# A change to a kernel

A Trainium2 kernel in raw Bass. Each change is traced through the code before it is run; then its result is given, and at the end why.

## The inputs

From the reference program:

~~~python
kernel_name = 'mk_seq_postln_d1_jaxref_r4_00a8a4'
_drawn_inputs = setup_inputs
def setup_inputs(seed: int=0):
    np.random.seed(seed)
    _w = jnp.asarray
    def _L0_attn_setup():
        import jax, jax.numpy as jnp
        import numpy as np
        import math
        D_MODEL = 1024
        NUM_HEADS = 32
        NUM_KV_HEADS = 8
        HEAD_DIM = D_MODEL // NUM_HEADS
        GROUP = NUM_HEADS // NUM_KV_HEADS
        SEQ_LEN = 512
        BATCH = 2
        ROPE_THETA = 10000.0
        def apply_rope(x, start_pos=0):
            b, h, s, hd = x.shape
            inv_freq = 1.0 / ROPE_THETA ** (jnp.arange(0, hd, 2, dtype=jnp.float32) / hd)
            pos = jnp.arange(start_pos, start_pos + s, dtype=jnp.float32)
            ang = pos[:, None] * inv_freq[None, :]
            cos = jnp.cos(ang).astype(x.dtype)
            sin = jnp.sin(ang).astype(x.dtype)
            xr = x[..., 0::2]
            xi = x[..., 1::2]
            out_r = xr * cos - xi * sin
            out_i = xr * sin + xi * cos
            return jnp.stack([out_r, out_i], axis=-1).reshape(b, h, s, hd)
        key = jax.random.key(seed)
        ks = jax.random.split(key, 5)
        qkv_dim = HEAD_DIM * (NUM_HEADS + 2 * NUM_KV_HEADS)
        scale = 1.0 / math.sqrt(D_MODEL)
        return {'x': jax.random.normal(ks[0], (BATCH, SEQ_LEN, D_MODEL), jnp.float32), 'w_qkv': jax.random.normal(ks[1], (qkv_dim, D_MODEL), jnp.float32) * scale, 'b_qkv': jax.random.normal(ks[2], (qkv_dim,), jnp.float32) * 0.01, 'w_o': jax.random.normal(ks[3], (D_MODEL, D_MODEL), jnp.float32) * scale, 'b_o': jax.random.normal(ks[4], (D_MODEL,), jnp.float32) * 0.01}
    _L0_attn_in = _L0_attn_setup()
    def _L0_ffn_setup():
        import jax, jax.numpy as jnp
        import numpy as np
        B, L, H, Dh, M = (4, 512, 16, 64, 256)
        D = H * Dh
        key = jax.random.key(seed)
        kx, ku, kd, kp = jax.random.split(key, 4)
        x = jax.random.normal(kx, (B, L, D), dtype=jnp.float32)
        up = jax.random.normal(ku, (H, Dh, M), dtype=jnp.float32)
        down = jax.random.normal(kd, (H, M, Dh), dtype=jnp.float32)
        perm = jax.random.permutation(kp, D)
        return {'x': x, 'up': up, 'down': down, 'perm': perm}
    _L0_ffn_in = _L0_ffn_setup()
    _d = {'L0_attn_x': _L0_attn_in['x'], 'L0_attn_w_qkv': _L0_attn_in['w_qkv'], 'L0_attn_b_qkv': _L0_attn_in['b_qkv'], 'L0_attn_w_o': _L0_attn_in['w_o'], 'L0_attn_b_o': _L0_attn_in['b_o'], 'L0_ffn_up': _L0_ffn_in['up'], 'L0_ffn_down': _L0_ffn_in['down'], 'L0_ffn_perm': _L0_ffn_in['perm']}
    _x0 = _d['L0_attn_x']
    _d['L0_attn_x'] = jax.random.normal(jax.random.fold_in(jax.random.key(seed), 1), (2, 2048, 1024), dtype=_x0.dtype)
    del _x0
    return _d
def setup_inputs(seed=0):
    import zlib
    import numpy as np
    out = dict(_drawn_inputs(seed))
    spreads = {}
    factors = {'L0_attn_b_qkv': 4.73, 'L0_attn_b_o': 5.895}
    for name, (base, spread) in spreads.items():
        noise = np.random.default_rng([zlib.crc32(name.encode()), seed]).standard_normal(out[name].shape)
        drawn = base * np.exp(spread * noise) if base else spread * noise
        out[name] = jnp.asarray(drawn.astype(out[name].dtype))
    for name, factor in factors.items():
        out[name] = (out[name] * factor).astype(out[name].dtype)
    return out
~~~

## The kernel

This version passes the check below. Parts that the changes do not touch are left out, as marked.

~~~python
from contextlib import ExitStack
import concourse.bass as bass
import numpy as np
from concourse import mybir
from concourse.alu_op_type import AluOpType as ALU
F32 = mybir.dt.float32
F32R = mybir.dt.float32r
I32 = mybir.dt.int32
U32 = mybir.dt.uint32
ACT = mybir.ActivationFunctionType
AX = mybir.AxisListType
P = 128
B, S, D = 2, 2048, 1024
T = B * S
H, KV, HD = 32, 8, 32
HALF = HD // 2
CH = 512
NCH = T // CH
CPB = S // CH
KT = D // P
NKV = KV * HD
QK_PAIRS = (H + KV) * HALF // P
HPT = P // HALF
EPS = 1e-5
LOWEST = -3.0e38
FH, FD, FM = 16, 64, 256
DMA = 16
def ds(start, size):
    return bass.ds(start, size)
def wait_apart(eng, sem, value, passed):
    eng.wait_ge(sem, value)
    eng.sem_inc(passed, 1)
def project(nc, x_chunks, wqkvT, bias_qk, bias_v, cos, sin, qk_halves, v_keys):
    with ExitStack() as ctx:
        def sb(name, shape, dt):
            return ctx.enter_context(nc.sbuf_tensor(name, shape, dt))
        def sem(name):
            return ctx.enter_context(nc.semaphore(name))
        NW = 2 * QK_PAIRS * P + NKV
        WC = 2 * P
        NB = NW // WC
        w_hi = sb("w_hi", [P, KT, NW], F32R)
        w_lo = sb("w_lo", [P, KT, NW], F32R)
# ... lines 44 to 54 left out
        ps_qk = ctx.enter_context(nc.psum_tensor("ps_qk", [P, 2, 2, CH], F32))
        ps_v = ctx.enter_context(nc.psum_tensor("ps_v", [P, 2, CH], F32))
        bias_in = sem("bias_in")
# ... lines 58 to 60 left out
        x_loaded = sem("x_loaded")
# ... lines 62 to 81 left out
            def load_x(c):
                sp.dma_start(x_in[:, :, :], x_chunks[ds(c, 1)].rearrange("c (k p) t -> p (c k) t", p=P)).then_inc(x_loaded, DMA)
# ... lines 84 to 208 left out
        def _(pe):
            pe.sem_inc(v_ready, 2)
            for it in range(ITER):
                for u in range(2):
                    c = it * 2 + u
                    pe.wait_ge(x_split, c + 1)
                    for j in range(QK_PAIRS):
# ... lines 216 to 218 left out
                        for part in range(2):
                            cols = slice((2 * j + part) * P, (2 * j + part + 1) * P)
                            terms = [(w, x, k) for k in range(KT) for w, x in ((w_hi, x_hi), (w_hi, x_lo), (w_lo, x_hi))]
                            for i, (w, x, k) in enumerate(terms):
                                ins = pe.matmul(ps_qk[:, j % 2 if u == 0 else (j + QK_PAIRS) % 2, part, :], w[:, k, cols], x[:, u, k, :],
# ... lines 224 to 226 left out
                    for t in range(CH // P):
# ... lines 228 to 231 left out
                        for i, (w, x, k) in enumerate(terms):
                            ins = pe.matmul(ps_v[:, t // 2, (t % 2) * NKV:(t % 2 + 1) * NKV],
                                            x[:, u, k, t * P:(t + 1) * P], w[:, k, cols],
                                            start=(i == 0), stop=(i == len(terms) - 1))
                        if t % 2 == 1:
                            ins.then_inc(v_ready, 1)
QT = S // P
NQ = B * KV
GRP = H // KV
STEPS = [(c, kt) for c in range(CPB) for kt in range((c + 1) * CH // P)]
NSTEP = len(STEPS)
TOTAL = NQ * NSTEP
CHUNK_END = [STEPS.index((c, (c + 1) * CH // P - 1)) + 1 for c in range(CPB)]
ROWS = 3 * HD
RING = 5
# ... lines 247 to 252 stand in the diff
MAXIMA = [(j, t, g) for c in range(CPB) for t in range(c * TPC, (c + 1) * TPC) for j in range(GRP) for g in range(c + 1)]
NMAX = len(MAXIMA)
def sequence():
    units, due = [], []
    for p in range(NQ):
        for n, one in enumerate(MAXIMA):
# ... lines 259 to 264 left out
UNITS = sequence()
# ... lines 266 to 280 left out
for turn in range(NSTEP):
    BESIDE.append(BESIDE[-1] + columns_beside((turn + LEAD) % NSTEP))
def units_before(x):
    p, turn = divmod(x + LEAD, NSTEP)
    if p >= NQ:
        return len(UNITS)
# ... lines 287 to 293 stand in the diff
def step_of_rows(p, c):
    n = UNITS.index((p, ("rows", c)))
    return next((x for x in range(TOTAL) if FIRST[x] <= n < FIRST[x + 1]), -1)
def place(x):
    p, step = divmod(x, NSTEP)
# ... lines 299 to 303 left out
def invert(dve, sums, parts, done):
    dve.reciprocal(sums, sums).then_inc(done, 1)
    for i in range(3):
        dve.wait_ge(done, 2 * i + 1)
        dve.tensor_copy(parts[:, i, :], sums).then_inc(done, 1)
# ... lines 309 to 315 stand in the diff
        def sem(name):
            return ctx.enter_context(nc.semaphore(name))
# ... lines 318 to 320 left out
        probs = sb("probs", [P, RING, GRP, CH], F32)
# ... lines 322 to 325 left out
        ident = sb("ident", [P, P], F32)
        causal = sb("causal", [P, CH], F32)
        scratch = sb("scratch", [P, MB, CH], F32)
        part_max = sb("part_max", [P, GRP, QT, CPB], F32)
        neg_max = sb("neg_max", [P, GRP, TPC], F32)
# ... lines 331 to 338 stand in the diff
        ps_m = ctx.enter_context(nc.psum_tensor("ps_m", [P, MB, CH], F32))
        causal_ready = sem("causal_ready")
        ones_ready = sem("ones_ready")
        ident_in = sem("ident_in")
        q_loaded = [sem(f"q_loaded{c}") for c in range(CPB)]
        kv_loaded = [sem(f"kv_loaded{i}") for i in range(2)]
# ... lines 345 to 359 left out
        dve_passed = sem("dve_passed")
        block = ctx.enter_context(nc.Block())
# ... lines 362 to 373 stand in the diff
            p, step = divmod(x, NSTEP)
            return p * NDIAG + sum(kt * P >= c * CH for c, kt in STEPS[:step + 1])
        @block.sync
        def _(sp):
            def load_q(p, c):
                b, g = divmod(p, KV)
                heads = qk_halves[b, g * GRP:(g + 1) * GRP, :, :, c * CH:(c + 1) * CH]
                sp.dma_start(q_st[0:HD, c, :, :].bitcast(F32), heads[:, 0:2].rearrange("h v i t -> (v i) h t")).then_inc(q_loaded[c], DMA)
                sp.dma_start(q_st[HD:ROWS, c, :, :].bitcast(F32), heads.rearrange("h v i t -> (v i) h t")).then_inc(q_loaded[c], DMA)
            def load_kv(p):
                b, g = divmod(p, KV)
                head = qk_halves[b, g + H].rearrange("v i t -> (v i) t")
                sp.dma_start(k_st[0:2 * HD, p % 2, :].bitcast(F32), head).then_inc(kv_loaded[p % 2], DMA)
                sp.dma_start(k_st[2 * HD:ROWS, p % 2, :].bitcast(F32), head[0:HD, :]).then_inc(kv_loaded[p % 2], DMA)
                sp.dma_start(v_st[:, p % 2, :, :], v_keys[b, g]).then_inc(kv_loaded[p % 2], DMA)
            def load_rows(p, c):
                sp.wait_ge(m_used, UNITS.index((p, ("rows", c))) + 1 + MB)
# ... lines 391 to 393 left out
            def store_o(x):
# ... lines 395 to 398 left out
                sp.dma_start(att_o[b, g * GRP:(g + 1) * GRP, :, c * CH:(c + 1) * CH].rearrange("h d t -> (h d) t"),
                             o_sb[:, n % 2, :]).then_inc(o_stored[n % 2], DMA)
            def store_l(x):
                p, c, _, _ = place(x)
                b, g = divmod(p, KV)
# ... lines 404 to 413 stand in the diff
                if step_of_rows(0, c) < 0:
                    load_rows(0, c)
            rows_at = {step_of_rows(q, c): (q, c) for q in range(NQ) for c in range(CPB) if step_of_rows(q, c) >= 0}
            for x in range(TOTAL + SUM_LAG + 1):
                p, step = divmod(x, NSTEP)
                if x < TOTAL and step == 2 and p + 1 < NQ:
                    if p:
                        sp.wait_ge(pv_done, p * NSTEP)
                    load_kv(p + 1)
                if ends_chunk(x - 1) and (x - 1) // NSTEP + 1 < NQ:
                    sp.wait_ge(s_ready, GRP * x)
                    load_q((x - 1) // NSTEP + 1, place(x - 1)[1])
                if x - 1 in rows_at:
                    load_rows(*rows_at[x - 1])
                if ends_chunk(x - LAG - 1):
# ... lines 429 to 434 stand in the diff
                    sp.dma_start(sums[:, :], att_l[0].rearrange("h (q t) -> (h q) t", t=CH)).then_inc(sums_in, DMA)
                if x == TOTAL - 6:
                    sp.wait_ge(inverted, INVERSE_STEPS)
                    sp.dma_start(inv_parts[0].rearrange("a h (q t) -> (h q) a t", t=CH), parts[:, :, :].bitcast(F32)).then_inc(inverses_out, DMA)
            for i in range(2):
# ... lines 440 to 450 stand in the diff
                    act.wait_ge(pv_done, x - RING + 1)
                    act.wait_ge(added, 2 * ((x - RING) // 2 + 1))
                for j in range(GRP):
                    n = x * GRP + j
                    act.wait_ge(s_ready, n + 1)
                    act.activation(probs[:, x % RING, j, off:CH], ps_s[:, n % SB, off:CH], ACT.Exp,
                                   scale=HD ** -0.5).then_inc(exp_done, 1)
            def copy_o(x):
# ... lines 459 to 462 left out
                act.activation(o_sb[:, n % 2, :], ps_o[:, :], ACT.Copy).then_inc(o_copied, 1)
            def copy_l(x):
# ... lines 465 to 468 left out
                act.activation(l_sb[:, n % 2, :], ps_l[:, :], ACT.Copy).then_inc(l_copied, 1)
            for x in range(TOTAL + SUM_LAG):
                if x < TOTAL:
                    exps(x)
                if ends_chunk(x - LAG):
# ... lines 474 to 479 stand in the diff
            pool.wait_ge(causal_ready, 1)
# ... lines 481 to 492 stand in the diff
                diagonal = probs[:, x % RING, :, off:off + P]
# ... lines 494 to 516 left out
        def _(dve):
# ... lines 518 to 536 left out
            def rows(n):
# ... lines 538 to 545 left out
                dve.tensor_tensor(max_rows[:, 1, :], turned, max_rows[:, 0, :].bitcast(F32), ALU.subtract).then_inc(m_used, 1)
            def maxima(ns):
                for n in ns:
# ... lines 549 to 563 stand in the diff
                p, one = UNITS[n]
# ... lines 565 to 570 stand in the diff
                else:
                    j, t, g = one
                    c = t // TPC
                    if (j, t % TPC, g) == (0, 0, 0):
                        pe.wait_ge(q_loaded[c], (p + 1) * Q_LOADS * DMA)
                        if c == 0:
                            pe.wait_ge(kv_loaded[p % 2], (p // 2 + 1) * KV_LOADS * DMA)
# ... lines 578 to 589 left out
            def values(x):
# ... lines 591 to 596 left out
                for j in range(GRP):
                    ins = pe.matmul(ps_o[j * HD:(j + 1) * HD, off:CH], v_st[:, p % 2, kt, :], probs[:, x % RING, j, off:CH],
                                    start=(kt == 0), stop=ends_chunk(x), skip_group_check=True)
                ins.then_inc(pv_done, 1)
            def pair_sums(x):
# ... lines 602 to 606 left out
                for j in range(GRP):
# ... lines 608 to 626 stand in the diff
                for j in range(GRP if x < TOTAL else 0):
# ... lines 628 to 636 left out
PIECE = 2
NPIECE = KT // PIECE
class Norm:
    def __init__(self, nc, ctx, ones, number, added, ahead, width):
        def sem(name):
            return ctx.enter_context(nc.semaphore(f"{name}_{number}"))
        self.ones, self.added, self.ahead, self.width = ones, added, ahead, width
        self.adds = KT // width - 1
        self.squares = ctx.enter_context(nc.sbuf_tensor(f"norm_squares_{number}", [P, KT, CH], F32))
        self.total = ctx.enter_context(nc.sbuf_tensor(f"norm_total_{number}", [P, 2, width, CH], F32))
        self.root = ctx.enter_context(nc.sbuf_tensor(f"norm_root_{number}", [P, CH], F32))
        self.eps = ctx.enter_context(nc.sbuf_tensor(f"norm_eps_{number}", [P, 1], F32))
        self.psum = ctx.enter_context(nc.psum_tensor(f"norm_psum_{number}", [P, 2, CH], F32))
# ... lines 650 to 654 left out
        self.scaled = sem("norm_scaled")
# ... lines 656 to 659 left out
    def add(self, pool, n, i, part, src):
        total = self.total[:, i, :, :]
        before = n * self.adds + part - 1
# ... lines 663 to 669 left out
    def pool_z(self, pool, n, z, parts):
        for part in parts:
            pool.wait_ge(self.added, n * KT + (part + 1) * self.width + self.ahead)
            self.add(pool, n, 0, part, z)
# ... lines 674 to 677 left out
    def pe(self, pe, n, i):
        pe.wait_ge(self.tallied[i], (n + 1) * self.adds)
        for k in range(self.width):
            ins = pe.matmul(self.psum[:, i, :], self.ones, self.total[:, i, k, :], start=(k == 0), stop=(k == self.width - 1))
        ins.then_inc(self.summed, 1)
    def pe_squares(self, pe, n):
        pe.wait_ge(self.scaled, n * (NPIECE + 1) + 1)
        for tile in range(KT):
            pe.wait_ge(self.squared, n * NPIECE + tile // PIECE + 1)
            ins = pe.matmul(self.psum[:, 1, :], self.ones, self.squares[:, tile, :], start=(tile == 0), stop=(tile == KT - 1))
        ins.then_inc(self.summed, 1)
    def piece(self, z, i):
        return z[:, i * PIECE:(i + 1) * PIECE, :]
# ... lines 691 to 702 left out
    def dve_invert(self, dve, n):
        dve.wait_ge(self.rooted, n + 1)
        dve.reciprocal(self.psum[:, 1, :], self.root[:, :]).then_inc(self.scaled, 1)
        dve.wait_ge(self.scaled, n * (NPIECE + 1) + 2)
    def dve_scale(self, dve, z, i):
        dve.tensor_tensor(self.piece(z, i), self.psum[:, 1, :].unsqueeze(1).to_broadcast([P, PIECE, CH]), self.piece(z, i),
                          ALU.mult).then_inc(self.scaled, 1)
    def scaled_at(self, n, i):
        return n * (NPIECE + 1) + i + 3
def chunks(eng, chunk, slots, before, after):
# ... lines 713 to 715 left out
    for it in range((NCH - before - after) // slots):
        for u in range(slots):
            chunk(it * slots + u + before, (u + before) % slots, before, True)
# ... lines 719 to 725 stand in the diff
        def sem(name):
            return ctx.enter_context(nc.semaphore(name))
# ... lines 728 to 732 left out
        a_hi = sb("a_hi", [P, KT, CH], F32R)
# ... lines 734 to 740 stand in the diff
        const_ready = sem("const_ready3")
        index_in = sem("index_in3")
        bias_in = sem("bias_in3")
# ... lines 744 to 746 left out
        first_in = [sem(f"first_in{k}") for k in range(KT)]
        att_loaded = sem("att_loaded")
        inv_loaded = [sem(f"inv_loaded{i}") for i in range(2)]
        heads_loaded = sem("heads_loaded")
# ... lines 751 to 757 stand in the diff
        a_used = sem("a_used")
        tile_ready = sem("tile_ready3")
# ... lines 760 to 765 stand in the diff
        @block.sync
        def _(sp):
            def att_source(c, tiles):
                return att_o[ds(c // CPB, 1), tiles.start * P // HD:tiles.stop * P // HD, :, ds((c % CPB) * CH, CH)] \
# ... lines 770 to 772 left out
            def load_inv(c):
                if c >= 2:
# ... lines 775 to 792 stand in the diff
                    load_att(c + 1)
                    if c + 1 == CPB:
                        sp.wait_ge(inverses_out, DMA)
                    load_inv(c + 1)
# ... lines 797 to 807 stand in the diff
            act.activation(heads_of[:, :, :], heads_in[:, :, :], ACT.Copy).then_inc(heads_ready, 1)
            def chunk(c, slot, past, more):
                for k in range(KT):
                    act.wait_ge(divided, c * KT + k + 1)
                    act.wait_ge(a_used, c * KT + k + 1)
                    act.activation(a_hi[:, k, :], att[:, k, :], ACT.Copy).then_inc(a_hi_done, 1)
                if past:
                    behind = z[:, (slot - 1) % ZS, :, :]
                    for i in range(NPIECE):
                        norm.act_square(act, c - 1, behind, i)
                    norm.act_root(act, c - 1)
            chunks(act, chunk, ZS, 1, 1)
            behind = z[:, (NCH - 1) % ZS, :, :]
            for i in range(NPIECE):
                norm.act_square(act, NCH - 1, behind, i)
# ... lines 823 to 856 stand in the diff
            norm.start_dve(dve)
            def divide(c, tiles):
                for k in tiles:
                    if c == 0:
                        dve.wait_ge(first_in[k], DMA)
                    elif k == 0:
                        dve.wait_ge(att_loaded, c * DMA)
                    dve.wait_ge(inv_spread, c * KT + k + 1)
# ... lines 865 to 871 stand in the diff
                    dve.wait_ge(tile_ready, c * (KT - 1) + m + 1)
                dve.scalar_tensor_tensor(out=z_of[:, m, :], in0=ps[:, m % 4, :], scalar=bo[:, m:m + 1],
                                         in1=z_of[:, m, :], op0=ALU.add, op1=ALU.add).then_inc(tile_used, 1)
            def scale(n, z_of):
                norm.dve_invert(dve, n)
                for i in range(NPIECE):
                    norm.dve_scale(dve, z_of, i)
            divide(0, range(KT))
            def cut(c):
                for k in range(KT):
                    dve.wait_ge(a_hi_done, c * KT + k + 1)
                    dve.tensor_tensor(a_lo[:, k, :], att[:, k, :], a_hi[:, k, :].bitcast(F32), ALU.subtract).then_inc(a_split, 1)
            def chunk(c, slot, past, more):
                behind = z[:, (slot - 1) % ZS, :, :]
                if not past:
# ... lines 887 to 893 stand in the diff
                        norm.dve_centre(dve, c - 1, behind)
                    if more and 1 <= m < 5:
                        divide(c + 1, (2 * m - 2, 2 * m - 1))
                    if past and m == 3:
                        scale(c - 1, behind)
                if more:
# ... lines 900 to 902 left out
            behind = z[:, (NCH - 1) % ZS, :, :]
# ... lines 904 to 907 left out
        def _(pe):
# ... lines 909 to 920 left out
            def chunk(c, slot, past, more):
                for m in range(KT):
                    pe.wait_ge(tile_used, c * KT + m + 1)
                    for k in range(KT):
                        if m == 0:
                            pe.wait_ge(a_split, c * KT + k + 1)
                        for i, (w, a) in enumerate(((w_hi, a_hi), (w_hi, a_lo), (w_lo, a_hi))):
                            ins = pe.matmul(ps[:, m % 4, :], w[:, k, m * P:(m + 1) * P], a[:, k, :],
# ... lines 929 to 942 left out
def feed(nc, x1, perm, up, down, out):
    with ExitStack() as ctx:
        def sb(name, shape, dt):
            return ctx.enter_context(nc.sbuf_tensor(name, shape, dt))
        def sem(name):
            return ctx.enter_context(nc.semaphore(name))
        MT = FM // P
        XS = 4
        x = sb("x4", [P, XS, KT, CH], F32)
        t_hi = sb("t_hi", [P, 2, KT, CH], F32R)
        t_lo = sb("t_lo", [P, 2, KT, CH], F32R)
        up_hi = sb("up_hi", [P, KT, FM], F32R)
# ... lines 955 to 961 stand in the diff
        const_ready = sem("const_ready4")
        index_in = sem("index_in4")
# ... lines 964 to 967 left out
        x_loaded = [sem(f"x_loaded4_{i}") for i in range(XS)]
# ... lines 969 to 971 left out
        gelu_done = sem("gelu_done")
        down_ready = sem("down_ready")
# ... lines 974 to 980 stand in the diff
        block = ctx.enter_context(nc.Block())
        out_rows = out.rearrange("c d t -> (c d) t")
        @block.sync
# ... lines 984 to 999 stand in the diff
            act.activation(up_hi[:, :, :], up_in[:, :, :], ACT.Copy).then_inc(up_hi_done, 1)
            def upper(c, pieces):
                for i in pieces:
                    act.wait_ge(x_loaded[c % XS], (c // XS * NPIECE + NPIECE) * DMA)
                    act.activation(norm.piece(t_hi[:, c % 2, :, :], i), norm.piece(x[:, c % XS, :, :], i), ACT.Copy).then_inc(t_hi_done, 1)
# ... lines 1005 to 1010 left out
            for c in range(NCH):
                behind = x[:, (c - 1) % XS, :, :]
# ... lines 1013 to 1024 left out
            for i in range(NPIECE):
                norm.act_square(act, NCH - 1, x[:, (NCH - 1) % XS, :, :], i)
            norm.act_root(act, NCH - 1)
        @block.gpsimd
        def _(pool):
# ... lines 1030 to 1048 stand in the diff
                if c >= 2:
# ... lines 1050 to 1062 stand in the diff
            norm.start_dve(dve)
            dve.wait_ge(up_hi_done, 1)
            dve.tensor_tensor(up_lo[:, :, :], up_in[:, :, :], up_hi[:, :, :].bitcast(F32), ALU.subtract).then_inc(up_split, 1)
            def lower(c, pieces):
                for i in pieces:
                    dve.wait_ge(t_hi_done, c * NPIECE + i + 1)
                    dve.tensor_tensor(norm.piece(t_lo[:, c % 2, :, :], i), norm.piece(x[:, c % XS, :, :], i),
                                      norm.piece(t_hi[:, c % 2, :, :], i).bitcast(F32), ALU.subtract).then_inc(t_split, 1)
            def add_tile(c, i):
                dve.wait_ge(down_ready, c * KT + i + 1)
                dve.tensor_tensor(x[:, c % XS, i, :], ps_d[:, i % 2, :], x[:, c % XS, i, :], ALU.add).then_inc(z_added, 1)
# ... lines 1074 to 1077 left out
            for c in range(NCH):
                behind = x[:, (c - 1) % XS, :, :]
# ... lines 1080 to 1096 left out
            behind = x[:, (NCH - 1) % XS, :, :]
# ... lines 1098 to 1102 left out
        def _(pe):
            norm.start_pe(pe)
            def up_pair(c, i):
                if i % PIECE == 0:
                    pe.wait_ge(t_split, c * NPIECE + i // PIECE + 1)
                for m in range(MT):
# ... lines 1109 to 1111 left out
                    for n, (w, t) in enumerate(terms):
                        for half in range(2):
                            part = slice(half * FD, (half + 1) * FD)
                            ins = pe.matmul(ps_u[:, m, half, :], w[part, i, m * P:(m + 1) * P], t[part, c % 2, i, :],
                                            start=(n == 0), stop=(n == len(terms) - 1), skip_group_check=True)
                    ins.then_inc(up_ready, 1)
            def down_pair(c, i):
                pe.wait_ge(gelu_done, (c * KT + i + 1) * MT)
                pe.wait_ge(z_added, c * KT + i + 1)
                for m in range(MT):
                    for half in range(2):
                        ins = pe.matmul(ps_d[half * FD:(half + 1) * FD, i % 2, :], w_dn[:, 2 * i + half, m, :], act_out[:, i % 2, m, half, :],
# ... lines 1124 to 1143 left out
def build(nc, arrays, phases=4):
    def given(name):
        a = arrays[name]
        return nc.dram_tensor(name, a.shape, mybir.dt.from_np(a.dtype), kind="ExternalInput").ap()
    def kept(name, shape):
        return nc.dram_tensor(name, shape, F32, kind="Internal").ap()
    g = {name: given(name) for name in arrays}
    out = nc.dram_tensor("out_0_dram", [NCH, D, CH], F32, kind="ExternalOutput").ap()
    qk_halves = kept("qk_halves", [B, H + KV, 4, HALF, S])
    v_keys = kept("v_keys", [B, KV, P, S // P, HD])
# ... lines 1154 to 1168 stand in the diff
    c = np.ascontiguousarray
    rows = np.arange((H + KV) * HD).reshape(QK_PAIRS, HPT, HALF, 2).transpose(0, 3, 1, 2).reshape(-1)
    perm = np.asarray(L0_ffn_perm)
    order = np.concatenate([rows, np.arange((H + KV) * HD, (H + 2 * KV) * HD)])
    inv_freq = np.float32(1.0) / np.power(np.float32(10000.0), np.arange(0, HD, 2, dtype=np.float32) / np.float32(HD))
    angle = np.arange(S, dtype=np.float32)[None, :] * inv_freq[:, None]
    return {
        "x_chunks": c(np.asarray(L0_attn_x).reshape(NCH, CH, D).transpose(0, 2, 1)),
# ... lines 1177 to 1187 stand in the diff
        "spread": c(np.tile(np.repeat(np.eye(H, dtype=np.float32), HD, axis=1).reshape(1, H, KT, P), (3, 1, 1, 1)).reshape(3 * H, KT, P)),
    }
def result(chunks):
    return np.ascontiguousarray(chunks.transpose(0, 2, 1).reshape(B, S, D))
# ... lines 1192 to 1199 left out
~~~

## The check

Each version is built for the chip and then run in the instruction-level simulator with its race detector on. The run must end, and the outputs must be finite and agree with the reference within bounds. A version can fail by a data race, a semaphore race, a deadlock, NaN or inf, wrong values, a read of memory that it has not written, or a refusal by the build. The simulator fills memory that was never written with NaN and refuses most reads of bytes that still belong to an earlier tile. The race detector takes semaphore waits and drains, with what follows from them, as order. Queue order serves between TensorE's matmuls and transposes, except in the row-tile case below; on another engine it does not order a compute instruction's write after an earlier compute instruction's read, whatever the distance. It also counts as data races, when nothing orders them, two engines on one PSUM bank and 32-partition quadrant, reads included; two matmuls from different row tiles of one tiling mode into one bank and quadrant; and two Pool instructions in which different Q7 cores both read or both write the same 16 partitions, the cores being counted from each operand's start partition. A wait on an engine's compute instruction covers its earlier compute instructions. Most reads of SBUF or PSUM bytes last written under another tensor's name are refused, padding included.

## Change 1, to the kernel above

~~~diff
--- before.py
+++ after.py
@@ -247,6 +247,7 @@
 SB, MB = 3, 3
 TPC = CH // P
 ROWS_AFTER = 5
+ROWS_AHEAD = 2
 LEAD = 20
 LAG = 2
 SUM_LAG = 4
@@ -287,7 +288,13 @@
     dealt = p * NMAX + sum(load * BESIDE[NSTEP] <= LOADS[NMAX] * BESIDE[turn] for load in LOADS[1:])
     n = PLACES[dealt - 1] + 1
     return n + 1 if n < len(UNITS) and UNITS[n][1][0] == "rows" else n
-FIRST = [units_before(x) for x in range(TOTAL + 1)]
+HEAD = [(max(end - ROWS_AHEAD, 0), UNITS.index((0, ("rows", c))) + 1) for c, end in enumerate([0] + CHUNK_END[:-1])] \
+    + [(NSTEP, units_before(NSTEP))]
+def units_at_first(x):
+    for (x0, n0), (x1, n1) in zip(HEAD, HEAD[1:]):
+        if x <= x1:
+            return n0 + (n1 - n0) * (x - x0) // (x1 - x0)
+FIRST = [units_at_first(x) if x < NSTEP else units_before(x) for x in range(TOTAL + 1)]
 EARLY = FIRST[0]
 def units_at(x):
     return range(FIRST[x], FIRST[x + 1]) if x < TOTAL else range(0)
@@ -309,7 +316,7 @@
         if i < 2:
             dve.wait_ge(done, 2 * i + 2)
             dve.tensor_tensor(sums, sums, parts[:, i, :].bitcast(F32), ALU.subtract).then_inc(done, 1)
-def attend(nc, qk_halves, v_keys, identity, w_o, perm, wo_hi, wo_lo, att_o, att_l, inv_parts):
+def attend(nc, qk_halves, v_keys, identity, w_o, perm, count, wo_hi, wo_lo, att_o, att_l, inv_parts, places):
     with ExitStack() as ctx:
         def sb(name, shape, dt):
             return ctx.enter_context(nc.sbuf_tensor(name, shape, dt))
@@ -331,8 +338,9 @@
         max_rows = sb("max_rows", [GRP * TPC, 2, P], F32R)
         sums = sb("sums", [P, CH], F32)
         parts = sb("parts", [P, 3, CH], F32R)
-        wo_rows = sb("wo_rows", [P, KT], I32)
-        wo_in = probs[:, 0:4, :, :].rearrange("p r h c -> p (r h c)").rearrange("p (k d) -> p k d", k=KT)
+        perm_rows = sb("perm_rows", [P, KT], I32)
+        counted = sb("counted", [P, KT], I32)
+        wo_in = sb("wo_in", [P, 2, D], F32)
         ps_s = ctx.enter_context(nc.psum_tensor("ps_s", [P, SB, CH], F32))
         ps_o = ctx.enter_context(nc.psum_tensor("ps_o", [P, CH], F32))
         ps_l = ctx.enter_context(nc.psum_tensor("ps_l", [P, CH], F32))
@@ -362,12 +370,12 @@
         sums_in = sem("sums_in")
         inverted = sem("inverted")
         inverses_out = sem("inverses_out")
-        wo_index_in = sem("wo_index_in")
-        wo_gathered = sem("wo_gathered")
-        wo_turned = sem("wo_turned")
+        index_in = sem("index_in")
+        places_out = sem("places_out")
+        wo_loaded = [sem(f"wo_loaded{i}") for i in range(2)]
         wo_hi_done = sem("wo_hi_done")
         wo_split = sem("wo_split")
-        WO_BANKS = [(k, m) for k in range(KT) for m in range(0, D, CH)]
+        WO_FROM = TOTAL - 2 * KT
         NDIAG = CPB * TPC
         Q_LOADS, KV_LOADS, ROW_LOADS = 2, 3, 2
         def diagonals_to(x):
@@ -404,10 +412,15 @@
                 n = p * CPB + c
                 sp.wait_ge(l_copied, n + 1)
                 sp.dma_start(att_l[b, g * GRP:(g + 1) * GRP, c * CH:(c + 1) * CH], l_sb[0:P:HD, n % 2, :]).then_inc(l_stored[n % 2], DMA)
-            sp.dma_start(wo_rows[:, :], perm).then_inc(wo_index_in, DMA)
+            def load_wo(k):
+                if k >= 2:
+                    sp.wait_ge(wo_split, k - 1)
+                sp.dma_start(wo_in[:, k % 2, :], w_o[k * P:(k + 1) * P, :]).then_inc(wo_loaded[k % 2], DMA)
             load_kv(0)
             load_q(0, 0)
             sp.dma_start(ident[:, :], identity).then_inc(ident_in, DMA)
+            sp.dma_start(perm_rows[:, :], perm).then_inc(index_in, DMA)
+            sp.dma_start(counted[:, :], count).then_inc(index_in, DMA)
             for c in range(1, CPB):
                 load_q(0, c)
             for c in range(CPB):
@@ -429,6 +442,10 @@
                     store_o(x - LAG - 1)
                 if ends_chunk(x - SUM_LAG - 1):
                     store_l(x - SUM_LAG - 1)
+                if WO_FROM - 2 <= x < WO_FROM:
+                    load_wo(x - WO_FROM + 2)
+                if WO_FROM < x < TOTAL - 2 and x % 2 == 0:
+                    load_wo((x - WO_FROM) // 2 + 1)
                 if x == TOTAL - LEAD + 1:
                     for i in range(2):
                         sp.wait_ge(l_stored[i], DMA * (NQ // B * CPB // 2))
@@ -440,11 +457,12 @@
                 sp.wait_ge(o_stored[i], DMA * (NQ * CPB // 2))
                 sp.wait_ge(l_stored[i], DMA * (NQ * CPB // 2))
             sp.wait_ge(inverses_out, DMA)
+            sp.wait_ge(places_out, KT * DMA)
         @block.scalar
         def _(act):
-            for i, (k, m) in enumerate(WO_BANKS):
-                act.wait_ge(wo_turned, i + 1)
-                act.activation(wo_hi[:, k, m:m + CH], ps_s[:, i % SB, :], ACT.Copy).then_inc(wo_hi_done, 1)
+            def round_wo(k):
+                act.wait_ge(wo_loaded[k % 2], (k // 2 + 1) * DMA)
+                act.activation(wo_hi[:, k, :], wo_in[:, k % 2, :], ACT.Copy).then_inc(wo_hi_done, 1)
             def exps(x):
                 off = place(x)[3]
                 if x >= RING:
@@ -474,6 +492,8 @@
                     copy_o(x - LAG)
                 if ends_chunk(x - SUM_LAG + 1):
                     copy_l(x - SUM_LAG + 1)
+                if WO_FROM <= x < TOTAL and x % 2 == 0:
+                    round_wo((x - WO_FROM) // 2)
         @block.gpsimd
         def _(pool):
             pool.memset(causal[:, :], 0.0).then_inc(causal_ready, 1)
@@ -481,12 +501,10 @@
             pool.affine_select(out=causal[:, CH - P:CH], in_=causal[:, CH - P:CH], compare_op=ALU.is_ge, fill=LOWEST,
                                base=0, pattern=[[-1, P]], channel_multiplier=1).then_inc(causal_ready, 1)
             pool.memset(ones[:, :], 1.0).then_inc(causal_ready, 1)
-            pool.wait_ge(wo_index_in, DMA)
-            pool.wait_ge(kv_loaded[0], KV_LOADS * DMA)
-            pool.wait_ge(q_loaded[0], Q_LOADS * DMA)
+            pool.wait_ge(index_in, 2 * DMA)
             for k in range(KT):
-                pool.indirect_dma_start(wo_in[:, k, :], None, w_o,
-                                        bass.IndirectOffsetOnAxis(ap=wo_rows[:, k:k + 1].bitcast(U32), axis=0)).then_inc(wo_gathered, DMA)
+                pool.indirect_dma_start(places, bass.IndirectOffsetOnAxis(ap=perm_rows[:, k:k + 1].bitcast(U32), axis=0),
+                                        counted[:, k:k + 1], None).then_inc(places_out, DMA)
             def mask(x):
                 off = place(x)[3]
                 pool.wait_ge(exp_done, GRP * (x + 1))
@@ -549,15 +567,16 @@
                     (rows if UNITS[n][1][0] == "rows" else unit)(n)
             dve.sem_inc(m_used, MB)
             maxima(range(EARLY))
-            for i, (k, m) in enumerate(WO_BANKS):
-                dve.wait_ge(wo_hi_done, i + 1)
-                dve.tensor_tensor(wo_lo[:, k, m:m + CH], ps_s[:, i % SB, :], wo_hi[:, k, m:m + CH].bitcast(F32),
-                                  ALU.subtract).then_inc(wo_split, 1)
+            def split_wo(k):
+                dve.wait_ge(wo_hi_done, k + 1)
+                dve.tensor_tensor(wo_lo[:, k, :], wo_in[:, k % 2, :], wo_hi[:, k, :].bitcast(F32), ALU.subtract).then_inc(wo_split, 1)
             for x in range(TOTAL):
                 maxima(units_at(x))
                 if x == TOTAL - LEAD + 4:
                     dve.wait_ge(sums_in, DMA)
                     invert(dve, sums[:, :], parts, inverted)
+                if x >= WO_FROM and x % 2 == 0:
+                    split_wo((x - WO_FROM) // 2)
         @block.tensor
         def _(pe):
             def unit(n):
@@ -565,6 +584,8 @@
                 bank = n % MB
                 pe.wait_ge(m_used, n + 1)
                 if one[0] == "rows":
+                    if n < EARLY:
+                        pe.wait_ge(ident_in, DMA)
                     pe.wait_ge(max_found, p * CPB + one[1] + 1)
                     pe.transpose(ps_m[0:GRP * TPC, bank, 0:P], neg_max[:, :, :].rearrange("p j t -> p (j t)"),
                                  ident[:, :]).then_inc(m_ready, 1)
@@ -608,19 +629,10 @@
                     ins = pe.matmul(ps_l[j * HD:(j + 1) * HD, off:CH], ones[:, :], pairs[:, x // 2 % 2, j, off:CH],
                                     start=(kt == 1), stop=ends_chunk(x), skip_group_check=True)
                 ins.then_inc(summed, 1)
-            pe.wait_ge(ident_in, DMA)
             pe.wait_ge(ones_ready, 1)
             pe.wait_ge(causal_ready, 3)
             for n in range(EARLY):
                 unit(n)
-            pe.wait_ge(wo_gathered, KT * DMA)
-            for i, (k, m) in enumerate(WO_BANKS):
-                if i >= SB:
-                    pe.wait_ge(wo_split, i - SB + 1)
-                for t in range(CH // P):
-                    ins = pe.transpose(ps_s[:, i % SB, t * P:(t + 1) * P], wo_in[:, m // P + t, k * P:(k + 1) * P], ident[:, :])
-                ins.then_inc(wo_turned, 1)
-            pe.wait_ge(wo_split, len(WO_BANKS))
             for x in range(TOTAL + SUM_LAG):
                 ns = units_at(x)
                 done = 0
@@ -719,7 +731,7 @@
     for c in range(NCH - after, NCH):
         chunk(c, c % slots, before, c < NCH - 1)
 ZS = 3
-def mix(nc, x_chunks, att_o, att_l, inv_parts, spread, w_hi, w_lo, bias_o, perm, x1):
+def mix(nc, x_chunks, att_o, att_l, inv_parts, spread, w_hi, w_lo, bias_o, places, x1):
     with ExitStack() as ctx:
         def sb(name, shape, dt):
             return ctx.enter_context(nc.sbuf_tensor(name, shape, dt))
@@ -734,7 +746,7 @@
         a_lo = sb("a_lo", [P, KT, CH], F32R)
         z = sb("z3", [P, ZS, KT, CH], F32)
         bo = sb("bo", [P, KT], F32)
-        rows = sb("rows3", [P, KT], I32)
+        rows = sb("rows3", [P, NCH, KT], I32)
         ones = sb("ones3", [P, P], F32)
         ps = ctx.enter_context(nc.psum_tensor("ps3", [P, 4, CH], F32))
         ps_i = ctx.enter_context(nc.psum_tensor("ps_i", [P, 2, CH], F32))
@@ -751,7 +763,7 @@
         heads_ready = sem("heads_ready")
         inv_spread = sem("inv_spread")
         rows_ready = sem("rows_ready3")
-        x_loaded = sem("x_loaded3")
+        x_loaded = [sem(f"x_loaded3_{i}") for i in range(ZS)]
         divided = sem("divided")
         a_hi_done = sem("a_hi_done")
         a_split = sem("a_split")
@@ -760,6 +772,7 @@
         tile_used = sem("tile_used3")
         stored = sem("stored3")
         passed = sem("passed3")
+        x1_rows = x1.rearrange("c d t -> (c d) t")
         norm = Norm(nc, ctx, ones[:, :], 1, tile_used, 4, 1)
         sums = sb("sums3", [P, CH], F32)[:, :]
         block = ctx.enter_context(nc.Block())
@@ -775,18 +788,18 @@
                     sp.wait_ge(inv_spread, (c - 1) * KT)
                 sp.dma_start(inv[:, c % 2, :].bitcast(F32),
                              inv_parts[c // CPB, :, :, (c % CPB) * CH:(c % CPB + 1) * CH].rearrange("a h t -> (a h) t")).then_inc(inv_loaded[c % 2], DMA)
-            def store(c, slot):
-                for i in range(NPIECE):
-                    sp.wait_ge(norm.scaled, norm.scaled_at(c, i))
-                    sp.dma_start(x1[ds(c, 1), i * PIECE * P:(i + 1) * PIECE * P, :].rearrange("c (k p) t -> p (c k) t", p=P),
-                                 norm.piece(z[:, slot, :, :], i)).then_inc(stored, DMA)
-            sp.dma_start(rows[:, :], perm).then_inc(index_in, DMA)
+            def load_x(c):
+                if c >= ZS:
+                    sp.wait_ge(stored, (c - ZS + 1) * KT * DMA)
+                sp.dma_start(z[:, c % ZS, :, :], x_chunks[c].rearrange("(k p) t -> p k t", p=P)).then_inc(x_loaded[c % ZS], DMA)
             load_inv(0)
             sp.dma_start(heads_in[:, :, :], spread).then_inc(heads_loaded, DMA)
             for k in range(KT):
                 sp.dma_start(att[:, k:k + 1, :], att_source(0, slice(k, k + 1))).then_inc(first_in[k], DMA)
             sp.dma_start(sums, att_l[1].rearrange("h (q t) -> (h q) t", t=CH)).then_inc(sums_in, DMA)
-            sp.sem_inc(stored, 2 * NPIECE * DMA)
+            load_x(0)
+            sp.dma_start(bo[:, :], bias_o).then_inc(bias_in, DMA)
+            sp.dma_start(rows[:, 0, :], places.rearrange("(k p) a -> p (k a)", p=P), allow_slow_non_contiguous=True).then_inc(index_in, DMA)
             def chunk(c, slot, past, more):
                 if more:
                     sp.wait_ge(a_split, (c + 1) * KT)
@@ -797,11 +810,10 @@
                 if c == 0:
                     sp.wait_ge(inverted, INVERSE_STEPS)
                     sp.dma_start(inv_parts[1].rearrange("a h (q t) -> (h q) a t", t=CH), parts[:, :, :].bitcast(F32)).then_inc(inverses_out, DMA)
-                if past:
-                    store(c - 1, (slot - 1) % ZS)
+                if more:
+                    load_x(c + 1)
             chunks(sp, chunk, ZS, 1, 1)
-            store(NCH - 1, (NCH - 1) % ZS)
-            sp.wait_ge(stored, (NCH + 2) * NPIECE * DMA)
+            sp.wait_ge(stored, NCH * KT * DMA)
         @block.scalar
         def _(act):
             act.wait_ge(heads_loaded, DMA)
@@ -823,34 +835,31 @@
             norm.act_root(act, NCH - 1)
         @block.gpsimd
         def _(pool):
-            x_rows = x_chunks.rearrange("c d t -> (c d) t")
-            def gather(c, slot):
-                wait_apart(pool, rows_ready, c + 1, passed)
-                for k in range(KT):
-                    pool.indirect_dma_start(z[:, slot, k, :], None, x_rows,
-                                            bass.IndirectOffsetOnAxis(ap=rows[:, k:k + 1].bitcast(U32), axis=0)).then_inc(x_loaded, DMA)
             pool.memset(ones[:, :], 1.0).then_inc(const_ready, 1)
             pool.memset(norm.eps[:, :], EPS).then_inc(const_ready, 1)
             pool.wait_ge(index_in, DMA)
-            pool.sem_inc(rows_ready, 1)
-            pool.wait_ge(first_in[KT - 1], DMA)
-            gather(0, 0)
-            for k in range(KT):
-                pool.indirect_dma_start(bo[:, k:k + 1], None, bias_o,
-                                        bass.IndirectOffsetOnAxis(ap=rows[:, k:k + 1].bitcast(U32), axis=0)).then_inc(bias_in, DMA)
-            pool.wait_ge(bias_in, KT * DMA)
+            for c in range(1, NCH):
+                pool.tensor_scalar(rows[:, c, :], rows[:, 0, :], float(c * D), None, ALU.add).then_inc(rows_ready, 1)
+            def scatter(c, slot):
+                if c:
+                    pool.wait_ge(rows_ready, c)
+                for k in range(KT):
+                    if k % PIECE == 0:
+                        wait_apart(pool, norm.scaled, norm.scaled_at(c, k // PIECE), passed)
+                    pool.indirect_dma_start(x1_rows, bass.IndirectOffsetOnAxis(ap=rows[:, c, k:k + 1].bitcast(U32), axis=0),
+                                            z[:, slot, k, :], None).then_inc(stored, DMA)
             def chunk(c, slot, past, more):
+                behind = (slot - 1) % ZS
                 if past:
-                    norm.pool_z(pool, c - 1, z[:, (slot - 1) % ZS, :, :], [KT - 1])
+                    norm.pool_z(pool, c - 1, z[:, behind, :, :], [KT - 1])
                     norm.pool_squares(pool, c - 1)
-                if more:
-                    wait_apart(pool, x_loaded, (c + 1) * KT * DMA, passed)
-                    pool.tensor_scalar(rows[:, :], rows[:, :], float(D), None, ALU.add).then_inc(rows_ready, 1)
-                    pool.wait_ge(stored, (c + 1) * NPIECE * DMA)
-                    gather(c + 1, (slot + 1) % ZS)
-                norm.pool_z(pool, c, z[:, slot, :, :], range(1, KT - 1))
+                norm.pool_z(pool, c, z[:, slot, :, :], range(1, 5))
+                if past:
+                    scatter(c - 1, behind)
+                norm.pool_z(pool, c, z[:, slot, :, :], range(5, KT - 1))
             chunks(pool, chunk, ZS, 1, 1)
             norm.pool_z(pool, NCH - 1, z[:, (NCH - 1) % ZS, :, :], [KT - 1])
+            scatter(NCH - 1, (NCH - 1) % ZS)
         @block.vector
         def _(dve):
             dve.sem_inc(tile_used, 4)
@@ -865,7 +874,7 @@
                     dve.tensor_tensor(att[:, k, :], ps_i[:, k % 2, :], att[:, k, :], ALU.mult).then_inc(divided, 1)
             def add_tile(c, m, z_of):
                 if m == 0:
-                    dve.wait_ge(x_loaded, (c + 1) * KT * DMA)
+                    dve.wait_ge(x_loaded[c % ZS], (c // ZS + 1) * DMA)
                 if m == KT - 1:
                     dve.wait_ge(a_used, (c + 2) * KT)
                 else:
@@ -887,7 +896,7 @@
                     cut(c)
                     dve.wait_ge(sums_in, DMA)
                     invert(dve, sums, parts, inverted)
-                    dve.wait_ge(bias_in, KT * DMA)
+                    dve.wait_ge(bias_in, DMA)
                 for m in range(KT - 1):
                     add_tile(c, m, z[:, slot, :, :])
                     if past and m == 0:
@@ -955,7 +964,7 @@
         up_lo = sb("up_lo", [P, KT, FM], F32R)
         w_dn = sb("w_dn", [P, FH, MT, FD], F32)
         act_out = sb("act_out", [P, 2, MT, 2, CH], F32)
-        rows = sb("rows4", [P, KT], I32)
+        rows = sb("rows4", [P, NCH, KT], I32)
         ones = sb("ones4", [P, P], F32)
         ps_u = ctx.enter_context(nc.psum_tensor("ps_u", [P, MT, 2, CH], F32))
         ps_d = ctx.enter_context(nc.psum_tensor("ps_d", [P, 2, CH], F32))
@@ -974,7 +983,6 @@
         z_added = sem("z_added")
         rows_ready = sem("rows_ready4")
         stored = sem("stored4")
-        scattered = sem("scattered")
         passed = sem("passed4")
         norm = Norm(nc, ctx, ones[:, :], 2, z_added, 2, PIECE)
         up_in = norm.squares[:, 0:KT // 2, :].rearrange("p a c -> p (a c)").rearrange("p (k m) -> p k m", k=KT)
@@ -984,16 +992,17 @@
         def _(sp):
             def load(c):
                 if c >= XS:
-                    sp.wait_ge(scattered, c - XS + 1)
+                    sp.wait_ge(stored, (c - XS + 1) * KT * DMA)
                 for i in range(NPIECE):
                     sp.dma_start(norm.piece(x[:, c % XS, :, :], i),
                                  x1[c, i * PIECE * P:(i + 1) * PIECE * P, :].rearrange("(k p) t -> p k t", p=P)).then_inc(x_loaded[c % XS], DMA)
             sp.dma_start(up_in[:, :, :], up).then_inc(up_loaded, DMA)
             load(0)
             sp.dma_start(w_dn[:, :, :, :], down).then_inc(down_in, DMA)
-            sp.dma_start(rows[:, :], perm).then_inc(index_in, DMA)
+            sp.dma_start(rows[:, 0, :], perm).then_inc(index_in, DMA)
             for c in range(1, NCH):
                 load(c)
+            sp.wait_ge(stored, NCH * KT * DMA)
         @block.scalar
         def _(act):
             act.wait_ge(up_loaded, DMA)
@@ -1030,19 +1039,16 @@
             pool.memset(ones[:, :], 1.0).then_inc(const_ready, 1)
             pool.memset(norm.eps[:, :], EPS).then_inc(const_ready, 1)
             pool.wait_ge(index_in, DMA)
-            pool.sem_inc(rows_ready, 1)
+            for c in range(1, NCH):
+                pool.tensor_scalar(rows[:, c, :], rows[:, 0, :], float(c * D), None, ALU.add).then_inc(rows_ready, 1)
             def scatter(n):
+                if n:
+                    pool.wait_ge(rows_ready, n)
                 for k in range(KT):
-                    if k == 0:
-                        pool.wait_ge(rows_ready, n + 1)
                     if k % PIECE == 0:
                         wait_apart(pool, norm.scaled, norm.scaled_at(n, k // PIECE), passed)
-                    pool.indirect_dma_start(out_rows, bass.IndirectOffsetOnAxis(ap=rows[:, k:k + 1].bitcast(U32), axis=0),
+                    pool.indirect_dma_start(out_rows, bass.IndirectOffsetOnAxis(ap=rows[:, n, k:k + 1].bitcast(U32), axis=0),
                                             x[:, n % XS, k, :], None).then_inc(stored, DMA)
-            def scattered_chunk(n):
-                wait_apart(pool, stored, (n + 1) * KT * DMA, scattered)
-                if n + 1 < NCH:
-                    pool.tensor_scalar(rows[:, :], rows[:, :], float(D), None, ALU.add).then_inc(rows_ready, 1)
             for c in range(NCH):
                 if c:
                     norm.pool_z(pool, c - 1, x[:, (c - 1) % XS, :, :], [NPIECE - 1])
@@ -1050,13 +1056,10 @@
                     scatter(c - 2)
                 if c:
                     norm.pool_squares(pool, c - 1)
-                if c >= 2:
-                    scattered_chunk(c - 2)
                 norm.pool_z(pool, c, x[:, c % XS, :, :], range(1, NPIECE - 1))
             norm.pool_z(pool, NCH - 1, x[:, (NCH - 1) % XS, :, :], [NPIECE - 1])
             for n in (NCH - 2, NCH - 1):
                 scatter(n)
-                scattered_chunk(n)
         @block.vector
         def _(dve):
             dve.sem_inc(z_added, 2)
@@ -1154,15 +1157,16 @@
     att_o = kept("att_o", [B, H, HD, S])
     att_l = kept("att_l", [B, H, S])
     inv_parts = kept("inv_parts", [B, 3, H, S])
+    places = nc.dram_tensor("places", [D, 1], I32, kind="Internal").ap()
     x1 = kept("x1", [NCH, D, CH])
     project(nc, g["x_chunks"], g["wqkvT"], g["bias_qk"], g["bias_v"], g["cos"], g["sin"], qk_halves, v_keys)
     with ExitStack() as ctx:
         wo_hi = ctx.enter_context(nc.sbuf_tensor("wo_hi", [P, KT, D], F32R))
         wo_lo = ctx.enter_context(nc.sbuf_tensor("wo_lo", [P, KT, D], F32R))
         if phases >= 2:
-            attend(nc, qk_halves, v_keys, g["identity"], g["w_o"], g["perm"], wo_hi, wo_lo, att_o, att_l, inv_parts)
+            attend(nc, qk_halves, v_keys, g["identity"], g["w_o"], g["perm"], g["count"], wo_hi, wo_lo, att_o, att_l, inv_parts, places)
         if phases >= 3:
-            mix(nc, g["x_chunks"], att_o, att_l, inv_parts, g["spread"], wo_hi, wo_lo, g["bias_o"], g["perm"], x1)
+            mix(nc, g["x_chunks"], att_o, att_l, inv_parts, g["spread"], wo_hi, wo_lo, g["bias_o"], places, x1)
     if phases >= 4:
         feed(nc, x1, g["perm"], g["up"], g["down"], out)
 def host_layout(L0_attn_x, L0_attn_w_qkv, L0_attn_b_qkv, L0_attn_w_o, L0_attn_b_o, L0_ffn_up, L0_ffn_down, L0_ffn_perm):
@@ -1177,11 +1181,12 @@
         "wqkvT": c(np.asarray(L0_attn_w_qkv)[order].T),
         "bias_qk": c(np.asarray(L0_attn_b_qkv)[rows].reshape(2 * QK_PAIRS, P).T),
         "bias_v": c(np.asarray(L0_attn_b_qkv)[(H + KV) * HD:]),
-        "w_o": c(np.asarray(L0_attn_w_o)),
-        "bias_o": c(np.asarray(L0_attn_b_o).reshape(D, 1)),
+        "w_o": c(np.asarray(L0_attn_w_o).T),
+        "bias_o": c(np.asarray(L0_attn_b_o).reshape(KT, P).T),
         "up": c(np.asarray(L0_ffn_up).reshape(KT, P, FM).transpose(1, 0, 2)),
         "down": c(np.asarray(L0_ffn_down).reshape(FH, FM // P, P, FD).transpose(2, 0, 1, 3)),
         "perm": c(perm.reshape(KT, P).T),
+        "count": c(np.arange(D, dtype=np.int32).reshape(KT, P).T),
         "cos": c(np.tile(np.cos(angle.astype(np.float64)).astype(np.float32), (HPT, 1))),
         "sin": c(np.tile(np.sin(angle.astype(np.float64)).astype(np.float32), (HPT, 1))),
         "identity": np.eye(P, dtype=np.float32),
~~~

### Trace

1. Hunks in order.
- `HEAD`/`units_at_first` re-deal the first 40 steps' maxima (`FIRST`, `EARLY`).
- `attend`: `perm_rows`, `counted`, `wo_in [P,2,D]`; semaphores `index_in`, `places_out`, `wo_loaded[2]`.
- sync: `load_wo`, two index loads, wait on `places_out`. scalar: `round_wo`. gpsimd: scatter into DRAM `places`. vector: `split_wo`. tensor: `ident_in` wait moves into `unit`; transposes through `ps_s` go.
- `mix`: `rows3 [P,NCH,KT]`, `x_loaded` per slot, plain x load, store becomes a Pool scatter on `stored`.
- `feed`: `rows4 [P,NCH,KT]`, `scattered` removed, `load` waits on `stored`.
- `build`/`host_layout`: `places`, `count`, transposed `w_o`, `bias_o` as [P,KT].

2. Deal of units. CPB=4, so `CHUNK_END` = [4,12,24,40], NSTEP=40, TOTAL=640. HEAD's steps are 0, 2, 10, 22, 40. `FIRST[0]` = index of rows (0,0) + 1, so `step_of_rows(0,0)` is -1 and that load is issued up front. `FIRST[2]`, `FIRST[10]` and `FIRST[22]` put rows (0,1), (0,2), (0,3) at steps 1, 9, 21. sync issues those loads at x = 2, 10, 22; the chunks' scores begin at 4, 12, 24. FIRST joins at 40 with the old `units_before(40)`.

3. Can two rows units share a step and lose one in `rows_at`? Chunk c has 16(c+1) maxima, 160 per pair. The p=0 rows lie 8 and 12 steps apart. In steps 22 to 40, rows (1,0) and (1,1) are about 32 units apart; even with all 160 units of pair 1 in those 18 steps (9 per step) they would fall in different steps. No key collides.

4. Can sync stall before a rows load that tensor needs? At x=4 it waits `s_ready` 16, scores 0 to 3, which use chunk 0 only. At x=6, `store_o` of step 3 needs scalar's x=5, whose chunk 1 rows went out at x=2. At x=12 it waits for scores through 11; rows (0,2) follow at x=10, before that. At x=24 rows (0,3) already went out at 22. No cycle in the printed lines; the scores' own wait is left out.

5. Does `load_q(1,c)` overwrite q still needed by chunk c's p=0 maxima? Those units precede rows (0,c), hence precede the scores that `s_ready` counts on the same tensor queue. In the other direction, unit (0,0,0) of chunk c waits `q_loaded[c]` at (p+1)*32. Pair 1's chunk 2 comes 48 units in, at most about five of them before step 22; its q load is at x=24. Even if tensor reached it early, sync's wait at 24 needs only scores through step 23, and the remaining 43 units at no more than 9 per step put the first such unit past step 24. Closed.

6. `ident`: rows (0,0) has n = EARLY-1, so `if n < EARLY: pe.wait_ge(ident_in, DMA)` runs before its transpose. Later transposes are behind it on the queue. Closed.

7. w_o stream. WO_FROM=624. `load_wo` runs at 622, 623 for k=0,1 and at 626, 628, ..., 636 for k=2..7: all eight. `round_wo` and `split_wo` run at 624, ..., 638. Load k waits `wo_split` k-1, that is split of k-2, which follows `wo_hi_done`, so both readers of slot k%2 are finished. Only one load per `wo_loaded[i]` is in flight.

8. Deadlock there? Vector at 624 first waits `sums_in`, issued by sync at 621, then inverts. Sync at 626 does `store_o(623)`, needing scalar's x=625; scalar's `round_wo(0)` at 624 needs the load from 622. Load 2 needs split 0, which needs scalar's 624. Scalar's round 7 at 638 needs load 7 at 636, which needs split 5 at 634. Sync at 634 waits `inverted`, made at vector's 624. Closed.

9. Removed waits: tensor's `wo_gathered` and `wo_split` guarded probs-as-staging and `ps_s`; neither is used for w_o now, so scores 0 start on untouched banks. Pool's kv and q waits only delayed gathers.

10. SBUF in `attend`, as slices and names imply: q_st 32768, k_st 16384, v_st 4096, probs 40960, pairs 16384, o_sb 4096, l_sb 4096, ones 128, ident 512, causal 2048, scratch 6144, part_max 1024, neg_max 64, max_rows 1024, sums 2048, parts 6144, two index tiles 64, wo_in 8192, wo_hi and wo_lo 65536. Sum 211712. The Trainium skill's SBUF page gives about 208 KiB usable. That leaves about 1,200 bytes. Some shapes come from left-out declarations, so this is a margin, not a proof. The `mix` and `feed` growth is 224 bytes each.

11. Values. `places[perm[i]] = i`: `perm_rows[p,k]` = perm[128k+p] and `counted[p,k]` = 128k+p. `mix` now computes feature m in natural order with w_o.T, natural bias and natural x, then writes row places[m]. So x1[i] = y[perm[i]], as before. Norm sums over features do not depend on order. The chunk offset c*D is at most 7168, exact in fp32. `rows` has all chunks' copies, so no index is overwritten under a DMA.

12. Who writes `places` before `mix` reads it? Eight scatters, and sync's `sp.wait_ge(places_out, KT * DMA)` before the block ends. A permutation covers all 1024 entries, so nothing is unwritten. Index inputs are waited by `index_in` 2*DMA, the full total.

13. z slots. `load_x(c+1)` waits `stored` (c-1)*128: scatters through chunk c-2, whose slot it reuses. For c=2, load 3 waits 128, scatter 0, issued in Pool's chunk 1. Pool, scalar and vector uses of z(c-2) lie behind `scaled`, which the scatter awaits. Vector reads z after `x_loaded[c % ZS]` at (c//3+1)*16, and the next load of that slot comes after its scatter. Closed.

14. Can `stored` be met by other increments? Scatter c-1 may be issued while some of scatter c-2 is in flight, so 128(c-1) could be reached with a mixture. The Trainium skill's DMA page warns of exactly that for two DMAs on one semaphore. The version before had the same shape: sync's store(c-1) needs only `scaled`, while Pool waited for store(c-2) on one `stored`, and that passed. That was an HWDGE queue; this is Pool's, one queue for all increments. `feed` has it as well: load 4 waits 128 while scatter 1 may run, where `scattered` used to keep chunks apart. This stays open as the main risk.

15. Pool order in `mix`: parts 1 to 4 of chunk c wait for `tile_used` through add 4, after vector's `scale(c-1)` at m=3. Scatter(c-1) then finds `scaled` met, and parts 5, 6 follow. Vector's scale needs `pool_squares(c-1)` at most, which is earlier on Pool. No cycle. The last scatter follows vector's final scale, and sync waits 1024.

16. `feed`: scatter(0) runs in Pool's c=2, load 4 waits for it, and compute of chunks 2 and 3 uses other slots. Final wait 1024 covers out.

17. Weighing: no certain fault. The possible ones rank as the shared `stored` count (C or B), then the margin of about 1,200 bytes in `attend` (H). The riskiest new access is `load_x` over a z slot, closed by `sp.wait_ge(stored, (c - ZS + 1) * KT * DMA)` if the detector takes one queue's completions in order. The forecast is a pass.

Verdict before the run: it passes the check (chance of passing: 75 in 100).

### Result

The version failed with a semaphore race.

~~~text
SemaphoreRace: Pool (I-36435) increments semaphore 185:stored3 from 128 to 144 and is not ordered after SP (I-35979)'s wait for it >= 128, which can be met by Pool (I-36360) (incremented it to 16), Pool (I-36363) (incremented it to 32), Pool (I-36368) (incremented it to 48), Pool (I-36371) (incremented it to 64), Pool (I-36376) (incremented it to 80), Pool (I-36379) (incremented it to 96), Pool (I-36384) (incremented it to 112), Pool (I-36387) (incremented it to 128) and also by Pool (I-36363) (incremented it to 32), Pool (I-36368) (incremented it to 48), Pool (I-36371) (incremented it to 64), Pool (I-36376) (incremented it to 80), Pool (I-36379) (incremented it to 96), Pool (I-36384) (incremented it to 112), Pool (I-36387) (incremented it to 128) and this update: on hardware the wait may pass after either.
~~~

## Trying a fix

Step 14 left this open. I-35979 is `load_x(3)` waiting `stored` >= 128; I-36435, from 128 to 144, is scatter 1's first completion and can replace scatter 0's I-36360. A repair can separate slots' counts. `feed` has the same slip in `load` and `scatter`.

~~~diff
--- before.py
+++ after.py
@@ -771,5 +771,5 @@
         tile_ready = sem("tile_ready3")
         tile_used = sem("tile_used3")
-        stored = sem("stored3")
+        stored = [sem(f"stored3_{i}") for i in range(ZS)]
         passed = sem("passed3")
         x1_rows = x1.rearrange("c d t -> (c d) t")
@@ -791,5 +791,5 @@
             def load_x(c):
                 if c >= ZS:
-                    sp.wait_ge(stored, (c - ZS + 1) * KT * DMA)
+                    sp.wait_ge(stored[c % ZS], c // ZS * KT * DMA)
                 sp.dma_start(z[:, c % ZS, :, :], x_chunks[c].rearrange("(k p) t -> p k t", p=P)).then_inc(x_loaded[c % ZS], DMA)
             load_inv(0)
@@ -814,5 +814,6 @@
                     load_x(c + 1)
             chunks(sp, chunk, ZS, 1, 1)
-            sp.wait_ge(stored, NCH * KT * DMA)
+            for i in range(ZS):
+                sp.wait_ge(stored[i], len(range(i, NCH, ZS)) * KT * DMA)
         @block.scalar
         def _(act):
@@ -848,5 +849,5 @@
                         wait_apart(pool, norm.scaled, norm.scaled_at(c, k // PIECE), passed)
                     pool.indirect_dma_start(x1_rows, bass.IndirectOffsetOnAxis(ap=rows[:, c, k:k + 1].bitcast(U32), axis=0),
-                                            z[:, slot, k, :], None).then_inc(stored, DMA)
+                                            z[:, slot, k, :], None).then_inc(stored[c % ZS], DMA)
             def chunk(c, slot, past, more):
                 behind = (slot - 1) % ZS
@@ -983,5 +984,5 @@
         z_added = sem("z_added")
         rows_ready = sem("rows_ready4")
-        stored = sem("stored4")
+        stored = [sem(f"stored4_{i}") for i in range(XS)]
         passed = sem("passed4")
         norm = Norm(nc, ctx, ones[:, :], 2, z_added, 2, PIECE)
@@ -993,5 +994,5 @@
             def load(c):
                 if c >= XS:
-                    sp.wait_ge(stored, (c - XS + 1) * KT * DMA)
+                    sp.wait_ge(stored[c % XS], c // XS * KT * DMA)
                 for i in range(NPIECE):
                     sp.dma_start(norm.piece(x[:, c % XS, :, :], i),
@@ -1003,5 +1004,6 @@
             for c in range(1, NCH):
                 load(c)
-            sp.wait_ge(stored, NCH * KT * DMA)
+            for i in range(XS):
+                sp.wait_ge(stored[i], len(range(i, NCH, XS)) * KT * DMA)
         @block.scalar
         def _(act):
@@ -1049,5 +1051,5 @@
                         wait_apart(pool, norm.scaled, norm.scaled_at(n, k // PIECE), passed)
                     pool.indirect_dma_start(out_rows, bass.IndirectOffsetOnAxis(ap=rows[:, n, k:k + 1].bitcast(U32), axis=0),
-                                            x[:, n % XS, k, :], None).then_inc(stored, DMA)
+                                            x[:, n % XS, k, :], None).then_inc(stored[n % XS], DMA)
             for c in range(NCH):
                 if c:
~~~

A slot's next scatter needs its next load, and that load follows the wait, so no uncounted increment can meet it. Final counts in `mix` are 384, 384 and 256, and in `feed` 256 for each of four slots. Five more semaphores are held, two in one phase and three in the other. A left-out use of `stored`, or a second fault later in `mix` or `feed`, remains possible but less likely than a pass. Chance of passing: 88 in 100.

The patched version passed the check.

The run confirms that per-slot counts in `mix` remove the reported race and that the whole kernel passes; the patched version was not run on a chip. The patch cures the fault and keeps the plain x loads, the scatters and their overlap. No run tested the `feed` hunks alone, but the printed `load` and `scatter` show the same slip. The printed lines show no other place to mend. Separate counts are one repair, not the only one: a Pool wait between chunks, as `scattered` made in `feed`, would also order the increments.

## Why change 1 failed

The message reports an uncounted increment that is not ordered after the wait. The rule is that an increment that a wait did not count, and that can stand in for one it counted, must be ordered after the wait, or after the increments that it counted. In `feed`, the removed `wait_apart(pool, stored, (n + 1) * KT * DMA, scattered)` kept the scatters of successive chunks apart. In the old `mix`, Pool itself waited on SP's stores.

A chip could be harmed. The Trainium skill's DMA page says that all 16 engines post +1 separately and warns against sharing one semaphore among DMAs in flight. A lagging engine could still read z slot 0 for scatter 0 while load 3 overwrites it.

The trace in hindsight. Step 14 left the mixture "open as the main risk". It leaned on the earlier `store`, which "passed", and on "one queue for all increments". Step 17 then made the pass depend on the detector taking "one queue's completions in order", which does not hold over 16 engines that finish separately. The check needed was whether `scatter(1)` waits for anything behind SP's wait or behind all of scatter 0's completions; the printed `scatter` waits only on `rows_ready` and `norm.scaled`. So step 13's "Closed" and step 17's "no certain fault" are false.

Step 16's "load 4 waits for it" is false in the same way. Step 14 named `scattered`, the removed guard in `feed`, yet step 16 did not ask what took its place. In the old `mix` the increments came from SP and the wait was Pool's; the printed lines do not fully show what ordered it, so its pass settled nothing for the new code.

The space total in step 10 adds up to 211712, and the build accepted the kernel. The patched version keeps those allocations.

To carry over. When a change removes the wait that kept successive DMA batches on one semaphore apart, or lets another engine wait on an intermediate count, check that the next batch's first increment is ordered after that wait or after the increments it counts; being issued on one queue orders it after neither.
